# A change to a kernel

A Trainium2 kernel in raw Bass. Each change is traced through the code before it is run; then its result is given, and at the end why.

## The inputs

From the reference program:

~~~python
kernel_name = 'mk_conv_preact_d1_conv_nhwc64_9be2af'
_drawn_inputs = setup_inputs
def setup_inputs(seed: int = 0):
    np.random.seed(seed)
    _w = jnp.asarray
    def _rec_inputs():
        import jax
        import jax.numpy as jnp
        _gk = jax.random.key(seed)
        x = -0.0001246 + 0.9999 * jax.random.normal(jax.random.fold_in(_gk, 1), (8192, 9, 9, 64), jnp.float32)
        return x
    x = _rec_inputs()
    def _L0_conv_setup():
        import jax, jax.numpy as jnp
        import numpy as np
        WS, STRIDE, GRID, HW = (3, 2, 4, 9)
        HEADS, HEAD_DIM, DIM = (4, 16, 64)
        INNER = HEADS * HEAD_DIM
        BATCH = 8192
        _RI = (np.arange(GRID) * STRIDE)[:, None] + np.arange(WS)[None, :]
        _coords = np.array([[x, y] for x in range(WS) for y in range(WS)])
        _REL = _coords[None, :, :] - _coords[:, None, :] + (WS - 1)
        key = jax.random.key(seed)
        ks = jax.random.split(key, 6)
        return {'x': jax.random.normal(ks[0], (BATCH, HW, HW, DIM), jnp.float32), 'w_qkv': jax.random.normal(ks[1], (3 * INNER, DIM), jnp.float32) * 0.05, 'pos_embedding': jax.random.normal(ks[2], (2 * WS - 1, 2 * WS - 1), jnp.float32), 'w1': jax.random.normal(ks[3], (DIM // 2, INNER), jnp.float32) * 0.05, 'b1': jnp.zeros((DIM // 2,), jnp.float32), 'ln_g': jnp.ones((DIM // 2,), jnp.float32), 'ln_b': jnp.zeros((DIM // 2,), jnp.float32), 'w2': jax.random.normal(ks[4], (DIM, DIM // 2), jnp.float32) * 0.05, 'b2': jnp.zeros((DIM,), jnp.float32)}
    _L0_conv_all = _L0_conv_setup()
    _L0_conv_in = {k: v for k, v in _L0_conv_all.items() if k in ('w_qkv', 'pos_embedding', 'w1', 'b1', 'ln_g', 'ln_b', 'w2', 'b2', )}
    del _L0_conv_all
    return {
        "x": x,
        "L0_conv_w_qkv": _L0_conv_in["w_qkv"],
        "L0_conv_pos_embedding": _L0_conv_in["pos_embedding"],
        "L0_conv_w1": _L0_conv_in["w1"],
        "L0_conv_b1": _L0_conv_in["b1"],
        "L0_conv_ln_g": _L0_conv_in["ln_g"],
        "L0_conv_ln_b": _L0_conv_in["ln_b"],
        "L0_conv_w2": _L0_conv_in["w2"],
        "L0_conv_b2": _L0_conv_in["b2"],
    }
def setup_inputs(seed=0):
    import zlib
    import numpy as np
    out = dict(_drawn_inputs(seed))
    spreads = {'L0_conv_b1': (0.0, 0.1),
     'L0_conv_ln_g': (1.0, 0.2),
     'L0_conv_ln_b': (0.0, 0.442),
     'L0_conv_b2': (0.0, 0.1)}
    factors = {}
    for name, (base, spread) in spreads.items():
        noise = np.random.default_rng([zlib.crc32(name.encode()), seed]).standard_normal(out[name].shape)
        drawn = base * np.exp(spread * noise) if base else spread * noise
        out[name] = jnp.asarray(drawn.astype(out[name].dtype))
    for name, factor in factors.items():
        out[name] = (out[name] * factor).astype(out[name].dtype)
    return out
~~~

## The kernel

This version passes the check below. Parts that the changes do not touch are left out, as marked.

~~~python
import concourse.bass as bass
from concourse import mybir
from contextlib import ExitStack
def build_windowed_attention(nc, x, w_qk_t, w_v_t, pos, w1_t, b1, ln_g, ln_b, w2_t, b2, out):
    fp32 = mybir.dt.float32
    ALU = mybir.AluOpType
    ACT = mybir.ActivationFunctionType
    AX = mybir.AxisListType
    HW, WS, GRID, STRIDE = 9, 3, 4, 2
    HEADS, HD = 4, 16
    C = HEADS * HD
    HID = C // 2
    PX = HW * HW
    NW = GRID * GRID
    NT = WS * WS
    NREL = (2 * WS - 1) ** 2
    P = 128
    NBLK = x.shape[0] // P
    NG = C // 2
    GN_N = 2 * PX
    FEAT = PX * C
    BANK = 512
# ... lines 23 to 28 left out
    SLOT_PX = 36
    SLOT = SLOT_PX * C
    NSLOT = 3
# ... lines 32 to 38 left out
    QK_JOBS = []
# ... lines 40 to 46 left out
    NQK = len(QK_JOBS)
    TOKENS = list(range(NT))[::-1]
    def jobs_for(i):
        return max(n for n, job in enumerate(QK_JOBS) for piece in job if piece[0] <= WS - 1 - i // WS) + 1
    NPIECES = len(pieces)
    GN_STEP = 4
    GN_PARTS = (C // 2 + GN_STEP - 1) // GN_STEP
    QK_FOLD = [n % 5 not in (1, 3) for n in range(NQK)]
    NFOLD = sum(QK_FOLD)
    AV_JOBS = [(q, j) for q in range(NT) for j in range(0, NT, 2)]
    AV_PER_TOKEN = (NT + 1) // 2
    NAV = len(AV_JOBS)
    AV_FOLD = [j + 1 < NT for q, j in AV_JOBS]
    NAVFOLD = sum(AV_FOLD)
    assert NAV % NSLOT == 0 and NQK % NSLOT == 0, (NAV, NQK)
    NPAIR = (PX + 1) // 2
    PAIRS_PER_BATCH = 4
    NXT = (NPAIR + PAIRS_PER_BATCH - 1) // PAIRS_PER_BATCH
    QKB = 2 * C
    NHB = (PX * HID + BANK - 1) // BANK
    TRI = 3
    NTRI = PX // TRI
    TRI_PER_BATCH = 4
    NYB = (NTRI + TRI_PER_BATCH - 1) // TRI_PER_BATCH
    YB = TRI_PER_BATCH * TRI * C
    NYSLOT = 2
    x_v = x.rearrange("(n p) r c f -> n p (r c f)", p=P)
    out_v = out.rearrange("(n p) r c f -> n p (r c f)", p=P)
    ctx = ExitStack()
    with ctx:
        def sb(name, shape):
            return ctx.enter_context(nc.sbuf_tensor(name, shape, fp32))
        def sem(name):
            return ctx.enter_context(nc.semaphore(name))
# ... lines 81 to 85 left out
        ec = sb("ec", [P, NT * NT * NW * HEADS])
        prob = ec[:, :].rearrange("p (i w j h) -> p i w j h", i=NT, w=NW, h=HEADS)
        canvas = ec[:, 0:FEAT].rearrange("p (x c) -> p x c", c=C)
        hid = ec[:, 0:PX * HID]
        hid_sq = ec[:, PX * HID:2 * PX * HID]
        slot = [sb(f"slot{n}", [P, SLOT]) for n in range(NSLOT)]
        xt = [sb(f"xt{n}", [P, BANK]) for n in range(2)]
# ... lines 93 to 102 left out
        h_ss = sb("h_ss", [P, PX])
        h_var = sb("h_var", [P, PX])
        h_rstd = sb("h_rstd", [P, PX])
        minus_half = sb("minus_half", [P, PX])
# ... lines 107 to 111 left out
        w1_pair = sb("w1_pair", [P, 4 * HID])
        b1_row = sb("b1_row", [P, HID])
        b1_mean = sb("b1_mean", [P, 1])
        b1_mid = sb("b1_mid", [P, HID])
        w2_tri = sb("w2_tri", [TRI * HID + 1, TRI * C])
        pos_sb = sb("pos_sb", [P, NREL])
        lng = sb("lng", [TRI * HID, 1])
        lnb = sb("lnb", [TRI * HID, 1])
        ps = ctx.enter_context(nc.psum_tensor("ps", [P, 8 * BANK], fp32))
        PROB_BANK, ATT_BANK = (0, 1), (2, 6)
        TURN_BANK, PROJ_BANK = 4, 5
        PJ = BANK // (NW * HEADS)
        def bank(n, count=1):
            return ps[:, n * BANK:(n + count) * BANK]
        weights_in = sem("weights_in")
        zeroed = sem("zeroed")
        ident_ready = sem("ident_ready")
        w1_steps = sem("w1_steps")
# ... lines 130 to 143 left out
        proj_copied = sem("proj_copied")
# ... lines 145 to 164 left out
        ct_turned = sem("ct_turned")
        ct_copied = sem("ct_copied")
        hid_done = sem("hid_done")
        hid_biased = sem("hid_biased")
        hid_squared = sem("hid_squared")
        hid_ss = sem("hid_ss")
        hid_var = sem("hid_var")
        hid_rstd = sem("hid_rstd")
# ... lines 173 to 177 left out
        STEPS = [("turn", 0, 0)]
        for t in range(NXT):
            if t + 1 < NXT:
                STEPS.append(("turn", t + 1, 0))
            STEPS += [("qk", t, m) for m in range(0, min(PAIRS_PER_BATCH, NPAIR - PAIRS_PER_BATCH * t), 2)]
            STEPS.append(("v", t, 0))
        STEPS_EARLY = 2
        STEPS_SOFTMAX = 6
        projections = [k for k, step in enumerate(STEPS) if step[0] != "turn"]
        NPROJ = sum((min(PAIRS_PER_BATCH, NPAIR - PAIRS_PER_BATCH * t) + 1) // 2 + 1 for t in range(NXT))
        assert NPROJ == len(projections) and len(STEPS) - STEPS_SOFTMAX <= NAV
        N_ADDS = 2 * WS - 1
        def projected(k):
            return sum(p < k for p in projections)
        TURN_AT = 3
        BIAS_AT = TURN_AT + 4
        SQUARE_AT = BIAS_AT + NHB - 1
        SUM_AT = SQUARE_AT + 2
        SCALE_AT = SUM_AT + 5
        TRI_AT = [SCALE_AT + n for n in (0, 1, 2, 4, 5, 6, 8, 9)]
        OUT_AT = [n + NSLOT for n in TRI_AT[1:]]
        MLP_STEPS = max(OUT_AT) + 1
        assert len(TRI_AT) == NYB + 1
        EARLY = WS
        GATHER_AT = [23, 24, 25, 30, 31, 32]
        SHIFT_AT = [26, 27, 28]
        EXP_AT = [30, 31, 32]
        assert all(jobs_for(TOKENS[q]) <= n + 1 for q, n in enumerate(GATHER_AT))
        assert EXP_AT[0] > TRI_AT[-2] and GATHER_AT[EARLY] > TRI_AT[-2] and GATHER_AT[0] > SUM_AT + NSLOT
        assert TOKENS[EARLY - 1] * NT * NW * HEADS >= PX * HID
        GN_AT = (0, GN_PARTS + 2, 2 * GN_PARTS + 6)
        GN_MEAN_AT, GN_VAR_AT = GN_AT[1] + 1, GN_AT[2] - 1
        assert GN_AT[2] + GN_PARTS <= NQK
        def after(eng, sem_, value):
            if isinstance(value, int) and value <= 0:
                return
            eng.wait_ge(sem_, value)
        def y_uses(s):
            return len(range(s, NYB, NYSLOT))
        def pair_rows(t, m):
            return slice(C, 2 * C) if PAIRS_PER_BATCH * t + m == NPAIR - 1 else slice(0, 2 * C)
        def pair_pixels(t, m):
            return 1 if PAIRS_PER_BATCH * t + m == NPAIR - 1 else 2
        def pairs_in(t):
            return min(PAIRS_PER_BATCH, NPAIR - PAIRS_PER_BATCH * t)
        def tris_in(t):
            return min(TRI_PER_BATCH, NTRI - TRI_PER_BATCH * t)
# ... lines 225 to 283 left out
        def _(pool):
            nc.gpsimd.memset(wqk[:, :], 0.0).then_inc(zeroed, 1)
            nc.gpsimd.memset(wv[:, :], 0.0).then_inc(zeroed, 1)
            nc.gpsimd.memset(w1_pair[:, :], 0.0).then_inc(zeroed, 1)
            nc.gpsimd.memset(w2_tri[:, :], 0.0).then_inc(zeroed, 1)
            nc.gpsimd.memset(ident[:, :], 0.0).then_inc(ident_ready, 1)
            nc.gpsimd.memset(minus_half[:, :], -0.5).then_inc(zeroed, 1)
            pool.wait_ge(ident_ready, 1)
            nc.gpsimd.affine_select(out=ident[:, :], in_=ident[:, :], compare_op=ALU.not_equal, fill=1.0,
                                    base=0, pattern=[[-1, P]], channel_multiplier=1).then_inc(ident_ready, 1)
            def group_rstd(b):
                pool.wait_ge(gn_var, b + 1)
                nc.gpsimd.tensor_tensor(g_rstd[:, :], g_var[:, :], minus_half[:, 0:NG], ALU.pow).then_inc(gn_rstd, 1)
            def pixel_rstd(b):
                pool.wait_ge(hid_var, b + 1)
                nc.gpsimd.tensor_tensor(h_rstd[:, :], h_var[:, :], minus_half[:, :], ALU.pow).then_inc(hid_rstd, 1)
            def add_pairs(b):
                for n in range(NAV):
                    if AV_FOLD[n]:
                        pool.wait_ge(av_multiplied, b * NAVFOLD + sum(AV_FOLD[:n + 1]))
                        s = slot[n % NSLOT]
                        nc.gpsimd.tensor_tensor(s[:, 0:NW * C], s[:, 0:NW * C], s[:, NW * C:2 * NW * C],
                                                ALU.add).then_inc(av_folded, 1)
            def block_work(b, preceded, follows):
                if preceded:
                    pixel_rstd(b - 1)
                if follows:
                    group_rstd(b + 1)
                add_pairs(b)
            pool.wait_ge(zeroed, 5)
            group_rstd(0)
            block_work(0, False, True)
            with pool.Fori(1, NBLK - 1) as b:
                block_work(b, True, True)
            block_work(NBLK - 1, True, False)
            pixel_rstd(NBLK - 1)
        @block.scalar
        def _(act):
            xg = xb[:, :].rearrange("p (x g c) -> p g x c", g=NG, c=2)
            def group_norm(b, part):
                first = part % GN_PARTS * GN_STEP
                groups = range(first, min(NG, first + GN_STEP))
                if part < GN_PARTS:
                    if part == 0:
                        act.wait_ge(x_in, 16 * (b + 1))
                    for g in groups:
                        nc.scalar.activation(xg[:, g], xg[:, g], ACT.Copy,
# ... lines 331 to 346 left out
            def project(b, parity, k):
                kind, t, m = STEPS[k]
                if kind == "turn":
                    act.wait_ge(xt_turned, b * NXT + t + 1)
                    if t >= 2:
                        act.wait_ge(proj_done, b * NPROJ + projected(STEPS.index(("v", t - 2, 0)) + 1))
                    else:
                        after(act, hid_done, (b - 1) * NHB)
                    nc.scalar.activation(xt[t % 2][:, 0:pairs_in(t) * P], bank(TURN_BANK)[:, 0:pairs_in(t) * P],
                                         ACT.Copy).then_inc(xt_copied, 1)
                    return
                act.wait_ge(proj_done, b * NPROJ + projected(k + 1))
                if kind == "qk":
                    px = 2 * (PAIRS_PER_BATCH * t + m)
                    n, width, dst = min(4, PX - px), QKB, qk
                else:
                    px = 2 * PAIRS_PER_BATCH * t
                    n, width, dst = min(8, PX - px), C, v[parity]
                nc.scalar.activation(dst[:, px:px + n, :],
                                     bank(PROJ_BANK)[:, 0:n * width].rearrange("p (x f) -> p x f", f=width),
                                     ACT.Copy).then_inc(proj_copied, 1)
            def copy_scores(b, n):
                if n == 0:
                    after(act, canvas_added, b * N_ADDS)
                act.wait_ge(qk_summed, b * NQK + n + 1)
                at = 0
                for piece in QK_JOBS[n]:
# ... lines 374 to 380 left out
                    at += cols
                ins.then_inc(score_copied, 1)
            def mlp(b, n, follows):
                if TURN_AT <= n < TURN_AT + NHB:
                    for t in range(2 * (n - TURN_AT), min(2 * (n - TURN_AT) + 2, NXT)):
                        act.wait_ge(ct_turned, b * NXT + t + 1)
                        if t < 2:
                            act.wait_ge(proj_done, (b + 2 if follows else b + 1) * NPROJ)
                        else:
                            act.wait_ge(hid_done, b * NHB + (t - 2) // 2 + 1)
                        nc.scalar.activation(xt[t % 2][:, 0:pairs_in(t) * P], bank(4 + t % 2)[:, 0:pairs_in(t) * P],
                                             ACT.Copy).then_inc(ct_copied, 1)
                if n == SQUARE_AT:
                    act.wait_ge(hid_biased, (b + 1) * NHB)
                    nc.scalar.activation(hid_sq, hid, ACT.Square).then_inc(hid_squared, 1)
                if n in TRI_AT[:NYB]:
                    t = TRI_AT.index(n)
                    w = tris_in(t) * P
                    act.wait_ge(ht_turned, b * NYB + t + 1)
                    if t >= 2:
                        act.wait_ge(y_done, b * NYB + t - 1)
                    nc.scalar.activation(gt[t % 2][0:TRI * HID, 0:w], bank(4 + t % 2)[0:TRI * HID, 0:w], ACT.Gelu,
                                         bias=lnb[:, :], scale=lng[:, :]).then_inc(gelu_done, 1)
            def gather(b, q):
                i = TOKENS[q]
                act.wait_ge(score_copied, b * NQK + jobs_for(i))
                if q < EARLY:
                    after(act, hid_ss, b)
                else:
                    after(act, ht_turned, b * NYB)
                for k in range(WS):
                    ins = nc.scalar.activation(
                        prob[:, i].rearrange("p (a b) (k f) h -> p a b k (f h)", a=GRID, k=WS)[:, :, :, k],
                        scores_of(i)[:, :, :, k].rearrange("p a b f h -> p a b (f h)"), ACT.Copy)
                ins.then_inc(gathered, 1)
            def exponentials(b, q):
                act.wait_ge(shifted, b * NT + q + 1)
                nc.scalar.activation(prob[:, TOKENS[q]], prob[:, TOKENS[q]], ACT.Exp).then_inc(exped, 1)
            def block_work(b, parity, preceded, follows):
                for n in range(NQK):
                    copy_scores(b, n)
                    if preceded:
                        mlp(b - 1, n, True)
                    for p, start in enumerate(GN_AT):
                        if follows and start <= n < start + GN_PARTS:
                            group_norm(b + 1, p * GN_PARTS + n - start)
                    if n in GATHER_AT:
                        gather(b, GATHER_AT.index(n))
                    if n in EXP_AT:
                        exponentials(b, EXP_AT.index(n))
                for q in range(len(GATHER_AT), NT):
                    gather(b, q)
                if follows:
                    for k in range(STEPS_EARLY):
                        project(b + 1, 1 - parity, k)
                for q in range(EARLY, NT):
                    exponentials(b, q)
                if follows:
                    for k in range(STEPS_EARLY, STEPS_SOFTMAX):
                        project(b + 1, 1 - parity, k)
                for n, (q, j) in enumerate(AV_JOBS):
                    if follows and STEPS_SOFTMAX + n < len(STEPS):
                        project(b + 1, 1 - parity, STEPS_SOFTMAX + n)
                    if (n + 1) % AV_PER_TOKEN:
                        continue
                    act.wait_ge(av_summed, b * NAV + n + 1)
                    o = so[:, :].rearrange("p (w i h d) -> p w i h d", w=NW, i=NT, h=HEADS)[:, :, TOKENS[q]]
                    s = bank(ATT_BANK[q % 2], 2).rearrange("p (w d h) -> p w h d", w=NW, h=HEADS)
                    for half in range(2):
                        w = slice(half * (NW // 2), (half + 1) * (NW // 2))
                        ins = nc.scalar.activation(o[:, w], s[:, w], ACT.Copy)
                    ins.then_inc(att_copied, 1)
                act.wait_ge(att_copied, (b + 1) * NT)
                for ki in range(WS - 1):
                    for kj in range(WS - 1):
                        nc.scalar.activation(window_view(canvas, ki, kj), folded(ki * WS + kj),
                                             ACT.Copy).then_inc(canvas_copied, 1)
# ... lines 458 to 473 left out
        def _(dve):
            dve.wait_ge(weights_in, 16 * (3 * 2 + 4 * TRI + 2))
            dve.wait_ge(zeroed, 5)
            for n in range(2):
                nc.vector.memset(gt[n][TRI * HID:TRI * HID + 1, :], 1.0)
            nc.vector.tensor_reduce(w1_mean[:, :], w1[:, :], AX.X, ALU.add).then_inc(w1_steps, 1)
            nc.vector.tensor_reduce(b1_mean[:, :], b1_row[:, :], AX.X, ALU.add).then_inc(w1_steps, 1)
            dve.wait_ge(w1_steps, 2)
            nc.vector.tensor_scalar(w1_mean[:, :], w1_mean[:, :], 1.0 / HID, None, ALU.mult).then_inc(w1_steps, 1)
            nc.vector.tensor_scalar(b1_mean[:, :], b1_mean[:, :], 1.0 / HID, None, ALU.mult).then_inc(w1_steps, 1)
            dve.wait_ge(w1_steps, 4)
            for m in range(2):
                rows = slice(m * C, (m + 1) * C)
                nc.vector.tensor_scalar(w1_pair[rows, m * HID:(m + 1) * HID], w1[rows, :], w1_mean[rows, :], None,
                                        ALU.subtract).then_inc(w1_steps, 1)
            nc.vector.tensor_scalar(b1_mid[:, :], b1_row[:, :], b1_mean[:, :], None, ALU.subtract).then_inc(w1_steps, 1)
            def group_mean(b):
                dve.wait_ge(gn_junk, (2 * b + 1) * NG)
                nc.vector.tensor_scalar(g_neg[:, :], g_sum[:, :], -1.0 / GN_N, None, ALU.mult).then_inc(gn_neg, 1)
            def group_variance(b):
                dve.wait_ge(gn_junk, (2 * b + 2) * NG)
                nc.vector.tensor_scalar(g_var[:, :], g_sq[:, :], 1.0 / GN_N, 1e-5, ALU.mult, ALU.add).then_inc(gn_var, 1)
            def group_offset(b):
                dve.wait_ge(gn_rstd, b + 1)
                nc.vector.tensor_tensor(g_off[:, :], g_neg[:, :], g_rstd[:, :], ALU.mult).then_inc(gn_off, 1)
            def qk_products(b, n):
                if n >= NSLOT:
# ... lines 501 to 567 left out
            def clear_edges(b):
                dve.wait_ge(av_summed, (b + 1) * NAV)
                last = canvas.rearrange("p (r c) f -> p r c f", c=HW)
                nc.vector.memset(last[:, HW - 1, :, :], 0.0).then_inc(canvas_cleared, 1)
                nc.vector.memset(last[:, 0:HW - 1, HW - 1, :], 0.0).then_inc(canvas_cleared, 1)
            def fold_windows(b):
                dve.wait_ge(canvas_copied, (b + 1) * (NT - N_ADDS))
                dve.wait_ge(canvas_cleared, 2 * (b + 1))
                later = [k for k in range(NT) if k // WS == WS - 1 or k % WS == WS - 1]
                for n, kpos in enumerate(later):
                    if n:
                        dve.wait_ge(canvas_added, b * N_ADDS + n)
                    src = so[:, :].rearrange("p (a b c k) -> p a b c k", a=GRID, b=GRID, k=NT)[:, :, :, :, kpos]
                    dst = window_view(canvas, *divmod(kpos, WS))
                    nc.vector.tensor_tensor(dst, dst, src, ALU.add).then_inc(canvas_added, 1)
            def mlp(b, n):
                if n == 1:
                    clear_edges(b)
                if n == 2:
                    fold_windows(b)
                if BIAS_AT <= n < BIAS_AT + NHB:
                    t = n - BIAS_AT
                    w = min(BANK, PX * HID - t * BANK)
                    dve.wait_ge(hid_done, b * NHB + t + 1)
                    nc.vector.tensor_tensor(hid[:, t * BANK:t * BANK + w].rearrange("p (x f) -> p x f", f=HID),
                                            bank(6 + t % 2)[:, 0:w].rearrange("p (x f) -> p x f", f=HID),
                                            b1_mid[:, None, :].to_broadcast([P, w // HID, HID]),
                                            ALU.add).then_inc(hid_biased, 1)
                if n == SUM_AT:
                    dve.wait_ge(hid_squared, b + 1)
                    nc.vector.tensor_reduce(h_ss[:, :], hid_sq.rearrange("p (x f) -> p x f", f=HID), AX.X,
                                            ALU.add).then_inc(hid_ss, 1)
                if n == SUM_AT + 1:
                    dve.wait_ge(hid_ss, b + 1)
                    nc.vector.tensor_scalar(h_var[:, :], h_ss[:, :], 1.0 / HID, 1e-5, ALU.mult,
                                            ALU.add).then_inc(hid_var, 1)
                if n == SCALE_AT:
                    dve.wait_ge(hid_rstd, b + 1)
                    h3 = hid.rearrange("p (x f) -> p x f", f=HID)
                    nc.vector.tensor_tensor(h3, h3, h_rstd[:, :, None].to_broadcast([P, PX, HID]),
                                            ALU.mult).then_inc(hid_scaled, 1)
                if n in OUT_AT:
                    t = OUT_AT.index(n)
                    s, tris = t % NYSLOT, tris_in(t)
                    dve.wait_ge(y_done, b * NYB + t + 1)
                    dve.wait_ge(again_in[s], 16 * (b * y_uses(s) + t // NYSLOT + 1))
                    for half in range(0, tris, 2):
                        w = min(2, tris - half) * TRI * C
                        o = yb[s][:, half * TRI * C:half * TRI * C + w]
                        ins = nc.vector.tensor_tensor(o, o, bank(6 + half // 2)[:, 0:w], ALU.add)
                    ins.then_inc(y_added, 1)
            def block_work(b, values, preceded, follows):
                for n in range(NQK + 1):
                    if n < NQK:
                        if n == 0:
                            dve.wait_ge(proj_copied, (b + 1) * NPROJ)
                        qk_products(b, n)
                    if n >= 1 and QK_FOLD[n - 1]:
                        qk_fold(b, n - 1)
                    if preceded:
                        mlp(b - 1, n)
                    if n in SHIFT_AT:
                        find_max(b, SHIFT_AT.index(n))
                    if n - 1 in SHIFT_AT:
                        take_max_away(b, SHIFT_AT.index(n - 1))
                    if follows and n == GN_MEAN_AT:
                        group_mean(b + 1)
                    if follows and n == GN_VAR_AT:
                        group_variance(b + 1)
                    if follows and n == GN_VAR_AT + 2:
                        group_offset(b + 1)
                if preceded:
                    for n in range(NQK + 1, MLP_STEPS):
                        mlp(b - 1, n)
                for q in range(EARLY, NT + 1):
                    if q < NT:
                        find_max(b, q)
                    if q > EARLY:
                        take_max_away(b, q - 1)
                    if q == 2 * EARLY:
                        totals(b, 0)
                scale_token(b, 0)
                for n, (q, j) in enumerate(AV_JOBS):
                    av_products(b, n, values)
                    if j == 0 and q + 1 < NT:
                        scale_token(b, q + 1)
                    if j == 4 and q in (0, 1):
                        totals(b, q + 1)
# ... lines 656 to 666 left out
        def _(pe):
            def turn(src, t, to, sem_):
                for m in range(pairs_in(t)):
                    at = min((PAIRS_PER_BATCH * t + m) * 2 * C, FEAT - 2 * C)
                    ins = nc.tensor.transpose(bank(to)[:, m * P:(m + 1) * P], src[:, at:at + 2 * C],
                                              ident[:, :])
                ins.then_inc(sem_, 1)
            def project(b, k):
                kind, t, m = STEPS[k]
                if kind == "turn":
                    if t == 0:
                        pe.wait_ge(x_normed, b + 1)
                        after(pe, y_added, (b - 1) * NYB)
                    else:
                        pe.wait_ge(xt_copied, b * NXT + t)
                    turn(xb, t, TURN_BANK, xt_turned)
                    return
                pe.wait_ge(xt_copied, b * NXT + t + 1)
                if projected(k):
                    pe.wait_ge(proj_copied, b * NPROJ + projected(k))
                pairs, weights, width = (range(m, min(m + 2, pairs_in(t))), wqk, QKB) if kind == "qk" else (
                    range(pairs_in(t)), wv, C)
                for k in pairs:
                    rows, n = pair_rows(t, k), pair_pixels(t, k) * width
                    at = (k - pairs[0]) * 2 * width
                    ins = nc.tensor.matmul(bank(PROJ_BANK)[:, at:at + n], xt[t % 2][rows, k * P:(k + 1) * P],
                                           weights[rows, 2 * width - n:2 * width], start=True, stop=True)
                ins.then_inc(proj_done, 1)
            def qk_sum(b, n):
                if QK_FOLD[n]:
                    pe.wait_ge(qk_folded, b * NFOLD + sum(QK_FOLD[:n + 1]))
                else:
                    pe.wait_ge(qk_whole_ready, b * (NQK - NFOLD) + n + 1 - sum(QK_FOLD[:n + 1]))
                if n >= 4:
                    pe.wait_ge(score_copied, b * NQK + n - 3)
                elif n == ATT_BANK[0]:
                    after(pe, att_copied, b * NT)
# ... lines 704 to 706 left out
                for d in range(terms):
                    ins = nc.tensor.matmul(bank(n % 4)[:, 0:px * HEADS], ident[:, :], s[:, :, d, :],
                                           start=(d == 0), stop=(d == terms - 1))
                ins.then_inc(qk_summed, 1)
            def av_sum(b, n):
                q, j = AV_JOBS[n]
                if AV_FOLD[n]:
                    pe.wait_ge(av_folded, b * NAVFOLD + sum(AV_FOLD[:n + 1]))
                else:
                    pe.wait_ge(av_whole_ready, b * (NAV - NAVFOLD) + n + 1 - sum(AV_FOLD[:n + 1]))
                if j == 0:
                    if q >= 2:
                        pe.wait_ge(att_copied, b * NT + q - 1)
                    elif q == 0:
                        pe.wait_ge(score_copied, (b + 1) * NQK)
                    else:
                        after(pe, y_added, b * NYB)
                terms = 1 if AV_FOLD[n] else min(2, NT - j)
                for m in range(terms):
                    for half in range(2):
                        ins = nc.tensor.matmul(bank(ATT_BANK[q % 2] + half), ident[:, :],
                                               slot[n % NSLOT][:, m * NW * C + half * BANK:m * NW * C + (half + 1) * BANK],
                                               start=(j == 0 and m == 0), stop=(j + 2 > NT - 1 and m == terms - 1))
                ins.then_inc(av_summed, 1)
            def mlp(b, n, follows):
                if TURN_AT < n <= TURN_AT + NHB:
                    hb = n - TURN_AT - 1
                    if hb >= 2:
                        pe.wait_ge(hid_biased, b * NHB + hb - 1)
                    for s in range(2 * hb, min(2 * hb + 2, NXT)):
                        pe.wait_ge(ct_copied, b * NXT + s + 1)
                        for k in range(pairs_in(s)):
                            rows, w = pair_rows(s, k), pair_pixels(s, k) * HID
                            at = ((s % 2) * PAIRS_PER_BATCH + k) * 2 * HID
                            pad = 2 * HID if at + 4 * HID <= BANK else 0
                            ins = nc.tensor.matmul(bank(6 + hb % 2)[:, at:at + w + pad],
                                                   xt[s % 2][rows, k * P:(k + 1) * P],
                                                   w1_pair[rows, 2 * HID - w:2 * HID + pad], start=True, stop=True)
                    ins.then_inc(hid_done, 1)
                if TURN_AT <= n < TURN_AT + NHB:
                    if n == TURN_AT:
                        pe.wait_ge(canvas_added, (b + 1) * N_ADDS)
                        pe.wait_ge(proj_copied, (b + 2 if follows else b + 1) * NPROJ)
                    for t in range(2 * (n - TURN_AT), min(2 * (n - TURN_AT) + 2, NXT)):
                        if t >= 2:
                            pe.wait_ge(ct_copied, b * NXT + t - 1)
                        turn(ec, t, 4 + t % 2, ct_turned)
                if n in TRI_AT:
                    t = TRI_AT.index(n)
                    if t == 0:
                        pe.wait_ge(hid_scaled, b + 1)
                    if t < NYB:
                        if t >= 2:
                            pe.wait_ge(gelu_done, b * NYB + t - 1)
                        for m in range(tris_in(t)):
                            at = (TRI_PER_BATCH * t + m) * TRI * HID
                            ins = nc.tensor.transpose(bank(4 + t % 2)[0:TRI * HID, m * P:(m + 1) * P],
                                                      hid[:, at:at + TRI * HID], ident[:, :])
                        ins.then_inc(ht_turned, 1)
                    if t >= 1:
                        s = t - 1
                        pe.wait_ge(gelu_done, b * NYB + s + 1)
                        if s:
                            pe.wait_ge(y_added, b * NYB + s)
                        for m in range(tris_in(s)):
                            ins = nc.tensor.matmul(bank(6 + m // 2)[:, (m % 2) * TRI * C:(m % 2 + 1) * TRI * C],
                                                   gt[s % 2][:, m * P:(m + 1) * P], w2_tri[:, :], start=True, stop=True)
                        ins.then_inc(y_done, 1)
            def block_work(b, preceded, follows):
                for n in range(NQK):
                    qk_sum(b, n)
                    if preceded:
                        mlp(b - 1, n, True)
                if preceded:
                    for n in range(NQK, MLP_STEPS):
                        mlp(b - 1, n, True)
                if follows:
                    for k in range(STEPS_SOFTMAX):
                        project(b + 1, k)
                for n in range(NAV):
                    av_sum(b, n)
                    if follows and STEPS_SOFTMAX + n < len(STEPS):
                        project(b + 1, STEPS_SOFTMAX + n)
            pe.wait_ge(ident_ready, 2)
            pe.wait_ge(weights_in, 16 * (3 * 2 + 4 * TRI + 2))
            pe.wait_ge(w1_steps, 7)
            for k in range(len(STEPS)):
                project(0, k)
            block_work(0, False, True)
# ... lines 796 to 800 left out
def kernel(x, L0_conv_w_qkv, L0_conv_pos_embedding, L0_conv_w1, L0_conv_b1, L0_conv_ln_g, L0_conv_ln_b, L0_conv_w2,
# ... lines 802 to 805 left out
    HEADS, HD = 4, 16
    C = HEADS * HD
# ... lines 808 to 821 left out
    args = [nc.dram_tensor(f"in_{n}", a.shape, mybir.dt.float32, kind="ExternalInput").ap() for n, a in arrays.items()]
    out = nc.dram_tensor("out_y", arrays["x"].shape, mybir.dt.float32, kind="ExternalOutput").ap()
# ... lines 824 to 827 left out
~~~

## The check

Each version is built for the chip and then run in the instruction-level simulator with its race detector on. The run must end, and the outputs must be finite and agree with the reference within bounds. A version can fail by a data race, a semaphore race, a deadlock, NaN or inf, wrong values, a read of memory that it has not written, or a refusal by the build. The simulator fills memory that was never written with NaN and refuses most reads of bytes that still belong to an earlier tile.

## Change 1, to the kernel above

~~~diff
--- before.py
+++ after.py
@@ -51,7 +51,8 @@
     NPIECES = len(pieces)
     GN_STEP = 4
     GN_PARTS = (C // 2 + GN_STEP - 1) // GN_STEP
-    QK_FOLD = [n % 5 not in (1, 3) for n in range(NQK)]
+    QK_WHOLE = (0, 1, 2, 3, 6, 8, 11, 13, 16, 18, 21, 23, 26, 28, 31)
+    QK_FOLD = [n not in QK_WHOLE for n in range(NQK)]
     NFOLD = sum(QK_FOLD)
     AV_JOBS = [(q, j) for q in range(NT) for j in range(0, NT, 2)]
     AV_PER_TOKEN = (NT + 1) // 2
@@ -63,6 +64,7 @@
     PAIRS_PER_BATCH = 4
     NXT = (NPAIR + PAIRS_PER_BATCH - 1) // PAIRS_PER_BATCH
     QKB = 2 * C
+    QUARTER = P // 4
     NHB = (PX * HID + BANK - 1) // BANK
     TRI = 3
     NTRI = PX // TRI
@@ -113,13 +115,16 @@
         b1_row = sb("b1_row", [P, HID])
         b1_mean = sb("b1_mean", [P, 1])
         b1_mid = sb("b1_mid", [P, HID])
+        b1_rest = sb("b1_rest", [P, HID])
+        b1_parts = ctx.enter_context(nc.sbuf_tensor("b1_parts", [3 * QUARTER, HID], mybir.dt.bfloat16))
+        b1_weights = ctx.enter_context(nc.sbuf_tensor("b1_weights", [3 * QUARTER, P], mybir.dt.bfloat16))
         w2_tri = sb("w2_tri", [TRI * HID + 1, TRI * C])
         pos_sb = sb("pos_sb", [P, NREL])
         lng = sb("lng", [TRI * HID, 1])
         lnb = sb("lnb", [TRI * HID, 1])
         ps = ctx.enter_context(nc.psum_tensor("ps", [P, 8 * BANK], fp32))
         PROB_BANK, ATT_BANK = (0, 1), (2, 6)
-        TURN_BANK, PROJ_BANK = 4, 5
+        TURN_BANK, PROJ_BANKS = 4, (5, 6, 7)
         PJ = BANK // (NW * HEADS)
         def bank(n, count=1):
             return ps[:, n * BANK:(n + count) * BANK]
@@ -165,7 +170,7 @@
         ct_turned = sem("ct_turned")
         ct_copied = sem("ct_copied")
         hid_done = sem("hid_done")
-        hid_biased = sem("hid_biased")
+        hid_copied = sem("hid_copied")
         hid_squared = sem("hid_squared")
         hid_ss = sem("hid_ss")
         hid_var = sem("hid_var")
@@ -181,19 +186,26 @@
                 STEPS.append(("turn", t + 1, 0))
             STEPS += [("qk", t, m) for m in range(0, min(PAIRS_PER_BATCH, NPAIR - PAIRS_PER_BATCH * t), 2)]
             STEPS.append(("v", t, 0))
-        STEPS_EARLY = 2
-        STEPS_SOFTMAX = 6
+        STEPS_SOFTMAX = 18
+        step_after = {(k - STEPS_SOFTMAX) * NAV // (len(STEPS) - STEPS_SOFTMAX): k
+                      for k in range(STEPS_SOFTMAX, len(STEPS))}
         projections = [k for k, step in enumerate(STEPS) if step[0] != "turn"]
+        NPROJ_SOFTMAX = sum(k < STEPS_SOFTMAX for k in projections)
         NPROJ = sum((min(PAIRS_PER_BATCH, NPAIR - PAIRS_PER_BATCH * t) + 1) // 2 + 1 for t in range(NXT))
-        assert NPROJ == len(projections) and len(STEPS) - STEPS_SOFTMAX <= NAV
+        assert NPROJ == len(projections) and len(step_after) == len(STEPS) - STEPS_SOFTMAX
+        SPLIT = [STEPS_SOFTMAX * n // (NT - WS) for n in range(NT - WS + 1)]
         N_ADDS = 2 * WS - 1
         def projected(k):
             return sum(p < k for p in projections)
-        TURN_AT = 3
-        BIAS_AT = TURN_AT + 4
-        SQUARE_AT = BIAS_AT + NHB - 1
-        SUM_AT = SQUARE_AT + 2
-        SCALE_AT = SUM_AT + 5
+        def proj_bank(k):
+            return PROJ_BANKS[projected(k) % 3] if k < STEPS_SOFTMAX else PROJ_BANKS[0]
+        TURN_AT = [3 + t // 2 for t in range(NXT)]
+        HID_AT = [TURN_AT[min(2 * k + 1, NXT - 1)] + 1 + 2 for k in range(NHB)]
+        assert all(TURN_AT[min(NXT - 1, (PX * HID - 1) // BANK + k + 1)] <= n for k, n in enumerate(HID_AT))
+        SUM_AT = [n + 4 for n in HID_AT]
+        VAR_BANKS = (0, NHB // 2, NHB)
+        VAR_AT = [SUM_AT[k - 1] + 1 for k in VAR_BANKS[1:]]
+        SCALE_AT = VAR_AT[-1] + 3
         TRI_AT = [SCALE_AT + n for n in (0, 1, 2, 4, 5, 6, 8, 9)]
         OUT_AT = [n + NSLOT for n in TRI_AT[1:]]
         MLP_STEPS = max(OUT_AT) + 1
@@ -203,7 +215,7 @@
         SHIFT_AT = [26, 27, 28]
         EXP_AT = [30, 31, 32]
         assert all(jobs_for(TOKENS[q]) <= n + 1 for q, n in enumerate(GATHER_AT))
-        assert EXP_AT[0] > TRI_AT[-2] and GATHER_AT[EARLY] > TRI_AT[-2] and GATHER_AT[0] > SUM_AT + NSLOT
+        assert EXP_AT[0] > TRI_AT[-2] and GATHER_AT[EARLY] > TRI_AT[-2] and GATHER_AT[0] > SUM_AT[-1] + NSLOT
         assert TOKENS[EARLY - 1] * NT * NW * HEADS >= PX * HID
         GN_AT = (0, GN_PARTS + 2, 2 * GN_PARTS + 6)
         GN_MEAN_AT, GN_VAR_AT = GN_AT[1] + 1, GN_AT[2] - 1
@@ -212,6 +224,10 @@
             if isinstance(value, int) and value <= 0:
                 return
             eng.wait_ge(sem_, value)
+        def hid_bank(t):
+            return slice(t * BANK, min((t + 1) * BANK, PX * HID))
+        def var_pixels(k):
+            return slice(VAR_BANKS[k] * BANK // HID, min(VAR_BANKS[k + 1] * BANK // HID, PX))
         def y_uses(s):
             return len(range(s, NYB, NYSLOT))
         def pair_rows(t, m):
@@ -294,9 +310,10 @@
             def group_rstd(b):
                 pool.wait_ge(gn_var, b + 1)
                 nc.gpsimd.tensor_tensor(g_rstd[:, :], g_var[:, :], minus_half[:, 0:NG], ALU.pow).then_inc(gn_rstd, 1)
-            def pixel_rstd(b):
-                pool.wait_ge(hid_var, b + 1)
-                nc.gpsimd.tensor_tensor(h_rstd[:, :], h_var[:, :], minus_half[:, :], ALU.pow).then_inc(hid_rstd, 1)
+            def pixel_rstd(b, k):
+                pool.wait_ge(hid_var, 2 * b + k + 1)
+                nc.gpsimd.tensor_tensor(h_rstd[:, var_pixels(k)], h_var[:, var_pixels(k)],
+                                        minus_half[:, var_pixels(k)], ALU.pow).then_inc(hid_rstd, 1)
             def add_pairs(b):
                 for n in range(NAV):
                     if AV_FOLD[n]:
@@ -306,7 +323,8 @@
                                                 ALU.add).then_inc(av_folded, 1)
             def block_work(b, preceded, follows):
                 if preceded:
-                    pixel_rstd(b - 1)
+                    pixel_rstd(b - 1, 0)
+                    pixel_rstd(b - 1, 1)
                 if follows:
                     group_rstd(b + 1)
                 add_pairs(b)
@@ -316,7 +334,8 @@
             with pool.Fori(1, NBLK - 1) as b:
                 block_work(b, True, True)
             block_work(NBLK - 1, True, False)
-            pixel_rstd(NBLK - 1)
+            pixel_rstd(NBLK - 1, 0)
+            pixel_rstd(NBLK - 1, 1)
         @block.scalar
         def _(act):
             xg = xb[:, :].rearrange("p (x g c) -> p g x c", g=NG, c=2)
@@ -363,7 +382,7 @@
                     px = 2 * PAIRS_PER_BATCH * t
                     n, width, dst = min(8, PX - px), C, v[parity]
                 nc.scalar.activation(dst[:, px:px + n, :],
-                                     bank(PROJ_BANK)[:, 0:n * width].rearrange("p (x f) -> p x f", f=width),
+                                     bank(proj_bank(k))[:, 0:n * width].rearrange("p (x f) -> p x f", f=width),
                                      ACT.Copy).then_inc(proj_copied, 1)
             def copy_scores(b, n):
                 if n == 0:
@@ -381,8 +400,8 @@
                     at += cols
                 ins.then_inc(score_copied, 1)
             def mlp(b, n, follows):
-                if TURN_AT <= n < TURN_AT + NHB:
-                    for t in range(2 * (n - TURN_AT), min(2 * (n - TURN_AT) + 2, NXT)):
+                for t in range(NXT):
+                    if TURN_AT[t] == n:
                         act.wait_ge(ct_turned, b * NXT + t + 1)
                         if t < 2:
                             act.wait_ge(proj_done, (b + 2 if follows else b + 1) * NPROJ)
@@ -390,9 +409,13 @@
                             act.wait_ge(hid_done, b * NHB + (t - 2) // 2 + 1)
                         nc.scalar.activation(xt[t % 2][:, 0:pairs_in(t) * P], bank(4 + t % 2)[:, 0:pairs_in(t) * P],
                                              ACT.Copy).then_inc(ct_copied, 1)
-                if n == SQUARE_AT:
-                    act.wait_ge(hid_biased, (b + 1) * NHB)
-                    nc.scalar.activation(hid_sq, hid, ACT.Square).then_inc(hid_squared, 1)
+                if n in HID_AT:
+                    t = HID_AT.index(n)
+                    at = hid_bank(t)
+                    src = bank(6 + t % 2)[:, 0:at.stop - at.start]
+                    act.wait_ge(hid_done, b * NHB + t + 1)
+                    nc.scalar.activation(hid[:, at], src, ACT.Copy).then_inc(hid_copied, 1)
+                    nc.scalar.activation(hid_sq[:, at], src, ACT.Square).then_inc(hid_squared, 1)
                 if n in TRI_AT[:NYB]:
                     t = TRI_AT.index(n)
                     w = tris_in(t) * P
@@ -405,7 +428,7 @@
                 i = TOKENS[q]
                 act.wait_ge(score_copied, b * NQK + jobs_for(i))
                 if q < EARLY:
-                    after(act, hid_ss, b)
+                    after(act, hid_ss, b * NHB)
                 else:
                     after(act, ht_turned, b * NYB)
                 for k in range(WS):
@@ -430,17 +453,14 @@
                         exponentials(b, EXP_AT.index(n))
                 for q in range(len(GATHER_AT), NT):
                     gather(b, q)
-                if follows:
-                    for k in range(STEPS_EARLY):
-                        project(b + 1, 1 - parity, k)
                 for q in range(EARLY, NT):
                     exponentials(b, q)
-                if follows:
-                    for k in range(STEPS_EARLY, STEPS_SOFTMAX):
-                        project(b + 1, 1 - parity, k)
+                    if follows:
+                        for k in range(SPLIT[q - EARLY], SPLIT[q - EARLY + 1]):
+                            project(b + 1, 1 - parity, k)
                 for n, (q, j) in enumerate(AV_JOBS):
-                    if follows and STEPS_SOFTMAX + n < len(STEPS):
-                        project(b + 1, 1 - parity, STEPS_SOFTMAX + n)
+                    if follows and n in step_after:
+                        project(b + 1, 1 - parity, step_after[n])
                     if (n + 1) % AV_PER_TOKEN:
                         continue
                     act.wait_ge(av_summed, b * NAV + n + 1)
@@ -487,6 +507,16 @@
                 nc.vector.tensor_scalar(w1_pair[rows, m * HID:(m + 1) * HID], w1[rows, :], w1_mean[rows, :], None,
                                         ALU.subtract).then_inc(w1_steps, 1)
             nc.vector.tensor_scalar(b1_mid[:, :], b1_row[:, :], b1_mean[:, :], None, ALU.subtract).then_inc(w1_steps, 1)
+            nc.vector.memset(b1_weights[:, :], 1.0 / QUARTER).then_inc(w1_steps, 1)
+            for k in range(3):
+                rows = slice(k * QUARTER, (k + 1) * QUARTER)
+                for m in range(k + 1):
+                    rest = b1_mid if m == 0 else b1_rest
+                    dve.wait_ge(w1_steps, 8 + k * (k + 1) + 2 * m)
+                    nc.vector.tensor_copy(b1_parts[rows, :], rest[rows, :]).then_inc(w1_steps, 1)
+                    dve.wait_ge(w1_steps, 9 + k * (k + 1) + 2 * m)
+                    nc.vector.tensor_tensor(b1_rest[rows, :], rest[rows, :], b1_parts[rows, :],
+                                            ALU.subtract).then_inc(w1_steps, 1)
             def group_mean(b):
                 dve.wait_ge(gn_junk, (2 * b + 1) * NG)
                 nc.vector.tensor_scalar(g_neg[:, :], g_sum[:, :], -1.0 / GN_N, None, ALU.mult).then_inc(gn_neg, 1)
@@ -585,24 +615,21 @@
                     clear_edges(b)
                 if n == 2:
                     fold_windows(b)
-                if BIAS_AT <= n < BIAS_AT + NHB:
-                    t = n - BIAS_AT
-                    w = min(BANK, PX * HID - t * BANK)
-                    dve.wait_ge(hid_done, b * NHB + t + 1)
-                    nc.vector.tensor_tensor(hid[:, t * BANK:t * BANK + w].rearrange("p (x f) -> p x f", f=HID),
-                                            bank(6 + t % 2)[:, 0:w].rearrange("p (x f) -> p x f", f=HID),
-                                            b1_mid[:, None, :].to_broadcast([P, w // HID, HID]),
-                                            ALU.add).then_inc(hid_biased, 1)
-                if n == SUM_AT:
-                    dve.wait_ge(hid_squared, b + 1)
-                    nc.vector.tensor_reduce(h_ss[:, :], hid_sq.rearrange("p (x f) -> p x f", f=HID), AX.X,
+                if n in SUM_AT:
+                    t = SUM_AT.index(n)
+                    squares = hid_sq[:, hid_bank(t)].rearrange("p (x f) -> p x f", f=HID)
+                    x0 = t * BANK // HID
+                    dve.wait_ge(hid_squared, b * NHB + t + 1)
+                    nc.vector.tensor_reduce(h_ss[:, x0:x0 + squares.shape[1]], squares, AX.X,
                                             ALU.add).then_inc(hid_ss, 1)
-                if n == SUM_AT + 1:
-                    dve.wait_ge(hid_ss, b + 1)
-                    nc.vector.tensor_scalar(h_var[:, :], h_ss[:, :], 1.0 / HID, 1e-5, ALU.mult,
-                                            ALU.add).then_inc(hid_var, 1)
+                if n in VAR_AT:
+                    k = VAR_AT.index(n)
+                    dve.wait_ge(hid_ss, b * NHB + VAR_BANKS[k + 1])
+                    nc.vector.tensor_scalar(h_var[:, var_pixels(k)], h_ss[:, var_pixels(k)], 1.0 / HID, 1e-5,
+                                            ALU.mult, ALU.add).then_inc(hid_var, 1)
                 if n == SCALE_AT:
-                    dve.wait_ge(hid_rstd, b + 1)
+                    dve.wait_ge(hid_rstd, 2 * (b + 1))
+                    dve.wait_ge(hid_copied, (b + 1) * NHB)
                     h3 = hid.rearrange("p (x f) -> p x f", f=HID)
                     nc.vector.tensor_tensor(h3, h3, h_rstd[:, :, None].to_broadcast([P, PX, HID]),
                                             ALU.mult).then_inc(hid_scaled, 1)
@@ -682,14 +709,16 @@
                     turn(xb, t, TURN_BANK, xt_turned)
                     return
                 pe.wait_ge(xt_copied, b * NXT + t + 1)
-                if projected(k):
-                    pe.wait_ge(proj_copied, b * NPROJ + projected(k))
+                before = projected(k) - 2 if k < STEPS_SOFTMAX else projected(k)
+                if before > 0:
+                    pe.wait_ge(proj_copied, b * NPROJ + before)
+                to = proj_bank(k)
                 pairs, weights, width = (range(m, min(m + 2, pairs_in(t))), wqk, QKB) if kind == "qk" else (
                     range(pairs_in(t)), wv, C)
                 for k in pairs:
                     rows, n = pair_rows(t, k), pair_pixels(t, k) * width
                     at = (k - pairs[0]) * 2 * width
-                    ins = nc.tensor.matmul(bank(PROJ_BANK)[:, at:at + n], xt[t % 2][rows, k * P:(k + 1) * P],
+                    ins = nc.tensor.matmul(bank(to)[:, at:at + n], xt[t % 2][rows, k * P:(k + 1) * P],
                                            weights[rows, 2 * width - n:2 * width], start=True, stop=True)
                 ins.then_inc(proj_done, 1)
             def qk_sum(b, n):
@@ -708,7 +737,7 @@
                     ins = nc.tensor.matmul(bank(n % 4)[:, 0:px * HEADS], ident[:, :], s[:, :, d, :],
                                            start=(d == 0), stop=(d == terms - 1))
                 ins.then_inc(qk_summed, 1)
-            def av_sum(b, n):
+            def av_sum(b, n, follows):
                 q, j = AV_JOBS[n]
                 if AV_FOLD[n]:
                     pe.wait_ge(av_folded, b * NAVFOLD + sum(AV_FOLD[:n + 1]))
@@ -721,6 +750,8 @@
                         pe.wait_ge(score_copied, (b + 1) * NQK)
                     else:
                         after(pe, y_added, b * NYB)
+                        if follows:
+                            pe.wait_ge(proj_copied, (b + 1) * NPROJ + NPROJ_SOFTMAX)
                 terms = 1 if AV_FOLD[n] else min(2, NT - j)
                 for m in range(terms):
                     for half in range(2):
@@ -729,28 +760,37 @@
                                                start=(j == 0 and m == 0), stop=(j + 2 > NT - 1 and m == terms - 1))
                 ins.then_inc(av_summed, 1)
             def mlp(b, n, follows):
-                if TURN_AT < n <= TURN_AT + NHB:
-                    hb = n - TURN_AT - 1
-                    if hb >= 2:
-                        pe.wait_ge(hid_biased, b * NHB + hb - 1)
-                    for s in range(2 * hb, min(2 * hb + 2, NXT)):
-                        pe.wait_ge(ct_copied, b * NXT + s + 1)
-                        for k in range(pairs_in(s)):
-                            rows, w = pair_rows(s, k), pair_pixels(s, k) * HID
-                            at = ((s % 2) * PAIRS_PER_BATCH + k) * 2 * HID
-                            pad = 2 * HID if at + 4 * HID <= BANK else 0
-                            ins = nc.tensor.matmul(bank(6 + hb % 2)[:, at:at + w + pad],
-                                                   xt[s % 2][rows, k * P:(k + 1) * P],
-                                                   w1_pair[rows, 2 * HID - w:2 * HID + pad], start=True, stop=True)
-                    ins.then_inc(hid_done, 1)
-                if TURN_AT <= n < TURN_AT + NHB:
-                    if n == TURN_AT:
+                for t in range(NXT):
+                    if TURN_AT[t] + 1 != n:
+                        continue
+                    hb = t // 2
+                    if t % 2 == 0:
+                        if hb >= 2:
+                            pe.wait_ge(hid_squared, b * NHB + hb - 1)
+                        at = hid_bank(hb)
+                        px = (at.stop - at.start) // HID
+                        nc.tensor.matmul(bank(6 + hb % 2)[:, 0:px * HID], b1_weights[:, :],
+                                         b1_parts[:, None, :].to_broadcast([3 * QUARTER, px, HID]),
+                                         start=True, stop=False)
+                    pe.wait_ge(ct_copied, b * NXT + t + 1)
+                    for k in range(pairs_in(t)):
+                        rows, w = pair_rows(t, k), pair_pixels(t, k) * HID
+                        at = ((t % 2) * PAIRS_PER_BATCH + k) * 2 * HID
+                        pad = 2 * HID if at + 4 * HID <= BANK else 0
+                        ins = nc.tensor.matmul(bank(6 + hb % 2)[:, at:at + w + pad], xt[t % 2][rows, k * P:(k + 1) * P],
+                                               w1_pair[rows, 2 * HID - w:2 * HID + pad], start=False,
+                                               stop=k == pairs_in(t) - 1 and (t % 2 == 1 or t == NXT - 1))
+                    if t % 2 or t == NXT - 1:
+                        ins.then_inc(hid_done, 1)
+                for t in range(NXT):
+                    if TURN_AT[t] != n:
+                        continue
+                    if t == 0:
                         pe.wait_ge(canvas_added, (b + 1) * N_ADDS)
                         pe.wait_ge(proj_copied, (b + 2 if follows else b + 1) * NPROJ)
-                    for t in range(2 * (n - TURN_AT), min(2 * (n - TURN_AT) + 2, NXT)):
-                        if t >= 2:
-                            pe.wait_ge(ct_copied, b * NXT + t - 1)
-                        turn(ec, t, 4 + t % 2, ct_turned)
+                    elif t >= 2:
+                        pe.wait_ge(ct_copied, b * NXT + t - 1)
+                    turn(ec, t, 4 + t % 2, ct_turned)
                 if n in TRI_AT:
                     t = TRI_AT.index(n)
                     if t == 0:
@@ -784,12 +824,12 @@
                     for k in range(STEPS_SOFTMAX):
                         project(b + 1, k)
                 for n in range(NAV):
-                    av_sum(b, n)
-                    if follows and STEPS_SOFTMAX + n < len(STEPS):
-                        project(b + 1, STEPS_SOFTMAX + n)
+                    av_sum(b, n, follows)
+                    if follows and n in step_after:
+                        project(b + 1, step_after[n])
             pe.wait_ge(ident_ready, 2)
             pe.wait_ge(weights_in, 16 * (3 * 2 + 4 * TRI + 2))
-            pe.wait_ge(w1_steps, 7)
+            pe.wait_ge(w1_steps, 8 + 3 * 4)
             for k in range(len(STEPS)):
                 project(0, k)
             block_work(0, False, True)
~~~

### Trace

1. The diff, hunk by hunk.
- `QK_FOLD` now comes from the tuple `QK_WHOLE`, which touches `NFOLD`, `qk_folded` and `qk_whole_ready`.
- `QUARTER = 32` is new.
- `b1_rest` (fp32), `b1_parts` (bf16 [96,32]) and `b1_weights` (bf16 [96,128]) are new in SBUF. `PROJ_BANKS` is (5,6,7).
- `hid_biased` becomes `hid_copied`.
- `STEPS_SOFTMAX = 18`, `step_after`, `SPLIT`, `proj_bank`, a `TURN_AT` list, `HID_AT`, `SUM_AT`, `VAR_AT` and `SCALE_AT` set a new schedule.
- Helpers `hid_bank` and `var_pixels` are added.
- Pool: `pixel_rstd` comes in two parts.
- ACT: the projection source bank changes, the hidden layer is copied and squared per bank, the gather threshold changes, and projections are interleaved with the exponentials.
- DVE: b1 is split into bf16 parts; sums and variances are done in parts.
- PE: projections rotate over three banks, `av_sum` gains a wait, and a bias matmul opens each hidden bank. `w1_steps` is awaited at 20.

2. `QK_WHOLE`. The old rule gave 1, 3, 6, 8, ..., 31 as whole jobs; jobs 0 and 2 join them, taking 13 to 15 if `NQK` is 33 (the job list is left out). PE waits `b * (NQK - NFOLD) + n + 1 - sum(QK_FOLD[:n + 1])`: n=0 gives 1, n=1 gives 2, n=2 gives 3, n=6 gives 5. The count follows the list. The bodies of `qk_products` and `qk_fold` are left out.

3. b1 split. `w1_steps` reaches 2+2+2+1 = 7, and the memset of `b1_weights` makes 8. For k=0: wait 8, copy to 9, wait 9, subtract to 10. For k=1: waits 10, 11, 12, 13, ending at 14. For k=2: waits 14 to 19, ending at 20. PE waits `8 + 3 * 4` = 20. Is `b1_rest` read before it is written? At m=0 the source is `b1_mid`; rows 32:64 of `b1_rest` are written by m=0 before m=1 reads them, and likewise rows 64:96. Operand starts are 0, 32 and 64, with both SBUF inputs in one quadrant. The sum over 96 rows weighted 1/32 gives high + middle + low, so the bias is right.

4. Numbers. PX=81, HID=32, so NHB = ceil(2592/512) = 6; NPAIR=41, NXT=11. STEPS has 11 turns, 21 qk and 11 v, 43 in all, with NPROJ=32. NAV=45, and `step_after` has 25 distinct keys up to 24*45//25 = 43. `SPLIT` is 0, 3, ..., 18 over q = 3..8. Twelve projections lie below k=18.

5. Projection banks. Projection p below 12 uses bank 5+p%3, and PE waits for `projected(k) - 2` copies, which means projection p-3 has been copied. At k=18, p=12, it waits for all 12 and uses bank 5. Can projection 1 of block b+1 hit bank 6 while DVE still reads y there? The first turn has `after(pe, y_added, (b - 1) * NYB)`, called with b+1, so every y of block b-1 has been added. Can attention of odd q overwrite a pending projection in 6 or 7? `pe.wait_ge(proj_copied, (b + 1) * NPROJ + NPROJ_SOFTMAX)` at q=1, j=0 closes it; ACT copies those twelve before its attention loop, needing only DVE's shifts and the PE's projections, so that wait does not stall.

6. Schedule. `TURN_AT` = [3,3,4,4,5,5,6,6,7,7,8]. `HID_AT[k] = TURN_AT[min(2k+1,10)] + 3` = [6,7,8,9,10,11]. `SUM_AT` = [10..15], `VAR_AT` = [13,16], `SCALE_AT` = 19. The assertion wants `TURN_AT[6+k]`, capped at index 10, at or below `HID_AT[k]`: 6≤6, 6≤7, 7≤8, 7≤9, 8≤10, 8≤11. It holds.

7. Overlay in `ec`. Square bank k writes up to column 2592+512k+511, which belongs to turn 6+k. Before writing bank 0 at n=6, ACT must know that turn 6 has read the canvas. In ACT's `mlp` the loop `if TURN_AT[t] == n:` comes before `if n in HID_AT:`, and at n=6 it waits `ct_turned` up to b*11+8. The memory is protected, but that puts a wait on PE ahead of the first square. Question: does PE depend on that first square before issuing turn 6?

8. PE's `mlp` at n=6. Its first loop takes `TURN_AT[t] + 1 == 6`, so t=4 and 5. At t=4, hb=2, and the line is `pe.wait_ge(hid_squared, b * NHB + hb - 1)`, i.e. 6b+1. Turns 6 and 7 are issued only in the second loop of the same call, after this. By the end of n=5 PE has issued turns 0..5, so `ct_turned` is 11b+6.

9. ACT up to the same point.
- n=3: waits `ct_turned` 11b+1 and 11b+2 and copies; nothing is squared.
- n=4: waits 11b+3, 11b+4 and `hid_done` 6b+1, which PE supplies at n=4.
- n=5: waits 11b+5, 11b+6 and `hid_done` 6b+2.
- n=6: for t=6, `act.wait_ge(ct_turned, b * NXT + t + 1)` is 11b+7. The first `hid_squared` increment of this block comes after it, in `if n in HID_AT:`.

10. The only increment of `hid_squared` is that ACT line, and its value is 6b there. PE needs 6b+1 before turn 6; ACT needs turn 6 before it can square bank 0. Each queue holds its later instructions behind the waiting one, so neither moves. With b=0, reached in block 1, the numbers are `hid_squared` 0 against 1 and `ct_turned` 6 against 7. Does another engine break it? DVE does not increment either semaphore. In the removed form PE waited on `hid_biased` from DVE at n=7, which did not pass through ACT's turn copies; the move of this release to ACT closes the ring.

11. Remaining places. The bias matmul with `start=True` covers px*HID columns, 512 or 32 for the last bank; later `start=False` matmuls add, and the pad columns take zero weights. In the last bank columns 32:96 have clear bits and are overwritten, as the Trainium skill's PSUM page states, and are never read. Operands are bf16 with fp32 output, 96 rows from partition 0. `pixel_rstd` parts cover pixels 0:48 and 48:81 with `hid_var` 2b+1 and 2b+2; scale waits `hid_rstd` 2b+2 and `hid_copied` 6b+6. Gather waits `hid_ss` at b*NHB, matching six sums per block. The new buffers add 448 bytes per partition.

12. Weighing. Nothing printed fails before block 1. There, at n=6, PE waits for the first square and ACT waits for turn 6, on every schedule, since both orders are fixed by program order. No wrong value or race in the printed lines is met earlier. The forecast is a deadlock.

Verdict before the run: it deadlocks (chance of passing: 3 in 100).

### Result

The version deadlocked.

~~~text
DeadlockException: Deadlock detected!
simulate(): machine quiescent with 9 timeline(s) still parked — deadlock:
  Core 0: PE waits for ACT, ACT waits for PE.
  The program has branches, so an instruction said to be still to come may never run.
  Core 0: PE is stuck at I-6561 (Matmult, kernel.py:772): hid_squared (Sem145) is 0 and must be >= 1. ACT I-1355 (Activation, kernel.py:418) would add 1, but comes 6 instructions after I-1345, where ACT is stuck; 23 more instructions would add to it.
  Core 0: ACT is stuck at I-1345 (RegisterAlu, just before kernel.py:410): ct_turned (Sem141) is 6 and must be >= 7. PE I-6443 (Matmult, kernel.py:698) adds 1 on each pass of its loop, and PE is stuck in that loop at I-6561; 32 more instructions would add to it.
  Core 0: SP is stuck at I-82 (DMACopy, kernel.py:290): y_added (Sem153) is 0 and must be >= 1. DVE I-3759 (TensorTensor, kernel.py:644) would add 1, but comes 71 instructions after I-3605, where DVE is stuck; 27 more instructions would add to it.
  Core 0: DVE is stuck at I-3605 (TensorTensor, kernel.py:538): qk_summed (Sem124) is 40 and must be >= 41. PE I-6371 (Matmult, kernel.py:737) adds 1 on each pass of its loop, and PE is stuck in that loop at I-6561; 65 more instructions would add to it.
  Core 0: PL is stuck at I-381 (TensorTensor, kernel.p
~~~

## Trying a fix

Step 10 found this ring: PE holds at `hid_squared` 0 of 1, ACT at `ct_turned` 6 of 7. Turn 6 must precede PE's wait, and ACT's first square must precede turn 6's copy, which needs `hid_done` 3 from that blocked PE step.

~~~diff
--- before.py
+++ after.py
@@ -401,4 +401,12 @@
                 ins.then_inc(score_copied, 1)
             def mlp(b, n, follows):
+                if n in HID_AT:
+                    t = HID_AT.index(n)
+                    at = hid_bank(t)
+                    src = bank(6 + t % 2)[:, 0:at.stop - at.start]
+                    act.wait_ge(ct_turned, b * NXT + min(NXT, (PX * HID - 1) // BANK + t + 2))
+                    act.wait_ge(hid_done, b * NHB + t + 1)
+                    nc.scalar.activation(hid[:, at], src, ACT.Copy).then_inc(hid_copied, 1)
+                    nc.scalar.activation(hid_sq[:, at], src, ACT.Square).then_inc(hid_squared, 1)
                 for t in range(NXT):
                     if TURN_AT[t] == n:
@@ -410,11 +418,4 @@
                         nc.scalar.activation(xt[t % 2][:, 0:pairs_in(t) * P], bank(4 + t % 2)[:, 0:pairs_in(t) * P],
                                              ACT.Copy).then_inc(ct_copied, 1)
-                if n in HID_AT:
-                    t = HID_AT.index(n)
-                    at = hid_bank(t)
-                    src = bank(6 + t % 2)[:, 0:at.stop - at.start]
-                    act.wait_ge(hid_done, b * NHB + t + 1)
-                    nc.scalar.activation(hid[:, at], src, ACT.Copy).then_inc(hid_copied, 1)
-                    nc.scalar.activation(hid_sq[:, at], src, ACT.Square).then_inc(hid_squared, 1)
                 if n in TRI_AT[:NYB]:
                     t = TRI_AT.index(n)
@@ -762,4 +763,13 @@
             def mlp(b, n, follows):
                 for t in range(NXT):
+                    if TURN_AT[t] != n:
+                        continue
+                    if t == 0:
+                        pe.wait_ge(canvas_added, (b + 1) * N_ADDS)
+                        pe.wait_ge(proj_copied, (b + 2 if follows else b + 1) * NPROJ)
+                    elif t >= 2:
+                        pe.wait_ge(ct_copied, b * NXT + t - 1)
+                    turn(ec, t, 4 + t % 2, ct_turned)
+                for t in range(NXT):
                     if TURN_AT[t] + 1 != n:
                         continue
@@ -783,13 +793,4 @@
                     if t % 2 or t == NXT - 1:
                         ins.then_inc(hid_done, 1)
-                for t in range(NXT):
-                    if TURN_AT[t] != n:
-                        continue
-                    if t == 0:
-                        pe.wait_ge(canvas_added, (b + 1) * N_ADDS)
-                        pe.wait_ge(proj_copied, (b + 2 if follows else b + 1) * NPROJ)
-                    elif t >= 2:
-                        pe.wait_ge(ct_copied, b * NXT + t - 1)
-                    turn(ec, t, 4 + t % 2, ct_turned)
                 if n in TRI_AT:
                     t = TRI_AT.index(n)
~~~

At n=6 PE issues turns 6 and 7 from copies made by n=5. ACT then squares bank 0 on `ct_turned` 7, PE fills bank 2, and `hid_done` 3 releases turn 6's copy. Steps 7 to 9 repeat this order. The explicit wait, 7 to 11 turns, keeps squares off unread canvas. No space is added. The remaining risk is a later fault the deadlock hid, perhaps in the bias sums or left-out lines; passing is likely. Chance of passing: 85 in 100.

The patched version stopped with an error in the simulator.

~~~text
RuntimeError: I-6715: start=False matmul into ps accumulates into some of its elements and overwrites others (their has_written bits differ): an earlier matmul of the group wrote a different footprint
~~~

### A second try, on top of the first

The run got past the first deadlock, and a fault that it hid now shows. I-6715 adds to some elements and overwrites others. The message names no line, but the printed shapes leave one candidate: turn 10, hb=5. There `hid_bank(5)` holds 2592 - 2560 = 32 columns, so the change's bias matmul with `start=True` writes 0:32. The following `start=False` matmul has `w` 32 and `pad` 64, because `at + 4 * HID` is 128, within BANK, and covers 0:96. Columns 32:96 have clear bits. Step 11 saw this and took it as harmless. The matmul must stay inside the bias footprint, so the pad is tested against the bank's own end; those extra columns are never read. Full banks have bias on all 512 columns and keep their pads.

~~~diff
--- before.py
+++ after.py
@@ -787,5 +787,5 @@
                         rows, w = pair_rows(t, k), pair_pixels(t, k) * HID
                         at = ((t % 2) * PAIRS_PER_BATCH + k) * 2 * HID
-                        pad = 2 * HID if at + 4 * HID <= BANK else 0
+                        pad = 2 * HID if hb * BANK + at + 4 * HID <= hid_bank(hb).stop else 0
                         ins = nc.tensor.matmul(bank(6 + hb % 2)[:, at:at + w + pad], xt[t % 2][rows, k * P:(k + 1) * P],
                                                w1_pair[rows, 2 * HID - w:2 * HID + pad], start=False,
~~~

For hb=5 the test is 2560 + 128 against 2592, so `pad` becomes 0 and the matmul covers exactly columns 0:32, all set by the bias. For hb 0 to 4 the end is (hb + 1) * 512, the old limit, so nothing else moves. No semaphore count or buffer changes. What remains is a wrong value or a race in later steps that neither run reached; the printed lines show none. Chance of passing: 88 in 100.

The patched version passed the check.

The run confirms both repairs together, in the simulator and not on a chip; it did not test the hunks alone. The turn wait also holds the copy into `hid`, which for bank k needs only turn k. Another place, not run: a bias matmul over columns 0:96 of the last bank.

## Why change 1 failed

Two rules decide the case. The first comes from the code: the PE and ACT queues run in program order, so a release must not stand behind a wait that its own waiter has still to satisfy. The passing kernel released the hidden bank through DVE's `hid_biased`, whose first increment did not stand behind ACT's copy of turn 6. The Trainium skill's page on debugging hangs lists an unsatisfiable set of semaphore waits as a cause of hangs, so a chip would hang too (not run).

The second comes from the simulator's refusal: in this kernel one `start=False` matmul may not add to some of its elements and overwrite others. Before the change each hidden-layer matmul had `start=True` and stood alone, so its pad needed no earlier matmul of the same width. The Trainium skill's PSUM page has the chip choose element by element, so there the extra columns would be overwritten, and nothing reads them. The second patch therefore meets the simulator's rule and changes no value that is read.

The trace in hindsight. Steps 8 to 10 decided the first fault. Step 10's "at n=7" holds for DVE, whose first `hid_biased` increment came at `BIAS_AT` = 7; with `TURN_AT = 3` and `hb = n - TURN_AT - 1`, PE first waited for it at n=6. Step 10's "did not pass through ACT's turn copies" is too wide: that first increment needed `hid_done` 1, and so ACT's copies of turns 0 and 1, but not the copy of turn 6. Step 7 is false for k=5 in "2592+512k+511" and "turn 6+k": the last bank has 32 columns and ends at 5183, in turn 10.

Step 11 found the last bank's clear bits and passed over them because the columns are never read; it did not ask whether the simulator accepts a matmul that mixes adding and overwriting.

Step 2 leaned on the unseen `QK_JOBS` for 33. `qk_summed` at 40 fits 33 + 7. The first result showed that block 0 and the start-up waits, `w1_steps` at 20 among them, let the run reach block 1; the patched version's pass also covers the later sums.

To carry over. When a buffer release moves to another engine, list, for each loop trip, what that engine waits for before the release, and check that none of it depends on what the waiting engine issues only after its own wait. When a `start=False` matmul becomes part of an accumulation group, check its whole footprint, pads included, against the written bits that the earlier matmuls left there: the simulator refused this kernel's mix of set and clear bits.
